# A change to a kernel

A Trainium2 kernel in raw Bass. Each change is traced through the code before it is run; then its result is given, and at the end why.

## The inputs

The reference program's inputs, by name, type and shape:

~~~text
L0_attn_x: float32 [4, 1024, 128]
L0_attn_W_in: float32 [128, 512]
L0_attn_conv_w: float32 [256, 4]
L0_attn_conv_b: float32 [256]
L0_attn_W_xproj: float32 [256, 40]
L0_attn_W_dt: float32 [8, 256]
L0_attn_b_dt: float32 [256]
L0_attn_A_log: float32 [256, 16]
L0_attn_D: float32 [256]
L0_attn_W_out: float32 [256, 128]
L0_ffn_wg: float32 [128, 8]
L0_ffn_w1: float32 [8, 128, 512]
L0_ffn_b1: float32 [8, 512]
L0_ffn_w2: float32 [8, 512, 128]
L0_ffn_b2: float32 [8, 128]
L1_attn_Wq: float32 [128, 128]
L1_attn_Wk: float32 [128, 128]
L1_attn_Wv: float32 [128, 128]
L1_attn_Wo: float32 [128, 128]
L1_attn_Wf1: float32 [128, 8]
L1_attn_Wf2: float32 [8, 128]
L1_attn_Wg1: float32 [128, 8]
L1_attn_Wg2: float32 [8, 128]
L1_attn_norm_weight: float32 [128]
L1_ffn_phi_w: float32 [2048, 128]
L1_ffn_phi_b: float32 [2048]
L1_ffn_expert_w: float32 [64, 128, 128]
L1_ffn_expert_b: float32 [64, 128]
~~~

## The kernel

This version passes the check below. Parts that the changes do not touch are left out, as marked.

~~~python
from contextlib import ExitStack
import numpy as np
import concourse.bass as bass
from concourse import mybir
F32 = mybir.dt.float32
BF16 = mybir.dt.bfloat16
U32 = mybir.dt.uint32
ALU = mybir.AluOpType
ACT = mybir.ActivationFunctionType
AX = mybir.AxisListType.X
P = 128
CHUNK = 512
EPS = 1e-5
LOWEST = -3.0e38
BATCH, TIME, D = 4, 1024, 128
TOKENS = BATCH * TIME
TILES = TOKENS // P
PER_BATCH = TIME // P
HALVES = TIME // CHUNK
CHUNKS = TOKENS // CHUNK
PER_CHUNK = CHUNK // P
E, K, H = 8, 2, 512
# ... lines 23 to 25 left out
ROW = D + 1
EC = CAP // CHUNK
FAR = float(1 << 20)
DI, DS, DCONV, RANK = 256, 16, 4, 8
DT = DI // P
# ... lines 31 to 40 left out
HW = SOFT // 2
NA = 5
GROUP = 4
# ... lines 44 to 46 left out
GROUPS = BATCH * DT
SCANS = GROUPS * DS
# ... lines 49 to 60 left out
def build(nc, a, out, disp, ytok, bvals, vrows):
    with ExitStack() as ctx:
# ... lines 63 to 65 left out
        def sem(name):
            if name not in sems:
                sems[name] = ctx.enter_context(nc.semaphore(name))
            return sems[name]
# ... lines 70 to 75 left out
        X = sb("X", [P, TILES, D])
        XN = sb("XN", [P, TILES, ROW])
        XT = sb("XT", [P, BATCH, CONV_PAD + TIME])
        ps = ctx.enter_context(nc.psum_tensor("ps", [P, 8, CHUNK], F32))
# ... lines 80 to 90 left out
        b2 = resident("b2", [P, E, D], a["L0_ffn_b2"].partition_broadcast(P))
# ... lines 92 to 98 left out
        W_out = resident("W_out", [P, DT, D], a["L0_attn_W_out"].rearrange("(k p) n -> p k n", p=P))
# ... lines 100 to 102 left out
        Wq = resident("Wq", [P, D], a["L1_attn_Wq"])
        Wk = resident("Wk", [P, D], a["L1_attn_Wk"])
        Wv = resident("Wv", [P, D], a["L1_attn_Wv"])
        Wo = resident("Wo", [P, D], a["L1_attn_Wo"])
        Wfg1 = resident("Wfg1", [P, P], a["h_Wfg1"])
        Wfg2 = resident("Wfg2", [P, 2, D], a["h_Wfg2"])
# ... lines 109 to 128 left out
        class Cut:
            def __init__(self):
                self.at = 0
            def __call__(self, shape, dt=F32):
# ... lines 133 to 135 left out
                assert self.at + words <= ARENA, (self.at + words, ARENA)
                t = arena[:, self.at:self.at + words]
                self.at += words
# ... lines 139 to 147 left out
        cut.at = ARENA - 6 * P
        setup_at = cut.at
# ... lines 150 to 155 left out
        w2s = cut([2, HB, D])
        dtile = cut([EC, PER_CHUNK, ROW])
        dT = stage
        hT = cut([EC, HB, CHUNK])
        yo = cut([YR, PER_CHUNK, D])
        yg = cut([TILES, K, D])
# ... lines 162 to 169 left out
        empty = cut([YR, PER_CHUNK])
        carry = cut([E])
        y_at = cut([YR * PER_CHUNK], U32)
        blank = yg[:, :, :, :].rearrange("p a b d -> p (a b d)")[:, 0:8 * ROW]
        diag_g = cut([K * TILES, P])
        assert cut.at <= setup_at, (cut.at, setup_at)
# ... lines 176 to 178 left out
        uc = cut([DT, BATCH, TIME])
# ... lines 180 to 188 left out
        cut.at = 0
# ... lines 190 to 197 left out
        cut.at += ODD
# ... lines 199 to 201 left out
        cut.at += 8 - ODD
# ... lines 203 to 214 left out
        We = cut([NEXP, D])
        Yt = cut([ST, D])
# ... lines 217 to 219 left out
        combine_at = cut.at
        eb = cut([ST, D])
        slots_at = cut.at
# ... lines 223 to 225 left out
        assert cut.at - combine_at == ST * CHUNK
        cut.at = combine_at
# ... lines 228 to 230 left out
        cut.at = NEXP * D
        Lc = cut([RING, HW])
        xts = cut([2, P])
        xns = cut([2, P])
        assert cut.at <= combine_at
        cut.at = slots_at
        Ed = cut([RING, HW])
        Dd = cut([RING, HW])
        mD = cut([RING, NH])
        sD = cut([RING, NH])
        rD = cut([RING, NH])
        mxC = cut([2, TILES, PSLOT])
        mCs = cut([TILES, 2 * PSLOT], BF16)
        flat = arena[:, 0:NEXP * D]
        t8 = flat[:, 0:4096].rearrange("p (a b) -> p a b", b=CHUNK)
        t4 = flat[:, 4096:6144].rearrange("p (a b) -> p a b", b=CHUNK)
        t2 = flat[:, 6144:7168].rearrange("p (a b) -> p a b", b=CHUNK)
        t1 = flat[:, 7168:7680]
        Rz = flat[:, 7680:8192]
# ... lines 250 to 255 stand in the diff
            return v - CHUNKS * s + (2 * CHUNKS - 2) * s + 1 if below(v, CHUNKS * s + 2) else 2 * (v - s)
        def less_m_count(s, v, t):
            return (ST - BY_PE[s]) * (v - CHUNKS * s - 2) + t - BY_PE[s] + 1 + s * (ST - BY_PE[0]) * (CHUNKS - 2)
        def done(m, c, j=0):
            fine = 4 * E // 2 - 2
            if isinstance(c, int) and c >= fine:
                return (fine + 2 * PER_CHUNK) * m + fine + PER_CHUNK * (c - fine) + j + 1
            return (fine + 2 * PER_CHUNK) * m + c + 1
        def below(i, n):
            return isinstance(i, int) and i < n
        def dispatch_loop(eng, units):
            units(0)
            units(1)
            with eng.Fori(2, UNITS // RING - 1) as i:
                units(i)
            units(UNITS // RING - 1)
        def stage_end(eng, k):
            eng.drain().then_inc(sem("stage"), 1)
            eng.wait_ge(sem("stage"), ENGINES * (k - 1))
        def hold(eng, s, value):
            eng.wait_ge(s, value)
            if not isinstance(value, int):
                eng.nop(nofuse=True)
# ... lines 279 to 288 left out
        def segments(n):
            at = {4: 0, 8: 4 * E, TILES: 12 * E}[n]
            return segs[:, at:at + n * E]
# ... lines 292 to 295 left out
        def _(sp_):
            def tokens_in(b):
                sp_.dma_start(X[:, PER_BATCH * b:PER_BATCH * (b + 1), :],
# ... lines 299 to 317 left out
            def experts(m, k):
                dsp = disp[m].rearrange("(e c j p) d -> p (e c) j d", c=EC, j=PER_CHUNK, p=P)
# ... lines 320 to 352 left out
                for r in range(YR):
                    sp_.wait_ge(sem(f"y_put{r}"), 16 * PER_CHUNK * E // 2 * (m + 1))
# ... lines 355 to 369 left out
            for g in range(SCANS):
# ... lines 371 to 374 left out
            sp_.wait_ge(sem("scan_sum"), SCANS)
# ... lines 376 to 390 left out
            for b in range(BATCH):
# ... lines 392 to 398 left out
                for v in range(HD):
                    n = HD * b + v
                    if n >= NB:
                        sp_.wait_ge(sem("scan_in"), SCANS + n + 1 - NB)
# ... lines 403 to 406 left out
            sp_.wait_ge(sem("ln_XT"), 8 * 6)
            soft(5, True)
            for c in range(CHUNKS):
                sp_.wait_ge(sem("s_add"), CHUNKS + c + 1)
                sp_.dma_start(out.rearrange("b (j p) d -> p (b j) d", p=P)[:, 4 * c:4 * (c + 1), :], X[:, 4 * c:4 * (c + 1), :])\
# ... lines 412 to 414 left out
        def _(pool):
# ... lines 416 to 419 left out
            for n in (PER_CHUNK, 2 * PER_CHUNK, TILES):
                pool.memset(segments(n).rearrange("p (e t) -> p e t", t=n)[:, :, 0:1], 0.0).then_inc(sem("ones"), 1)
            pool.memset(eps[:, :], EPS).then_inc(sem("ones"), 1)
            def experts(m, k):
                pool.wait_ge(sem("disp_zero"), 16 * (m + 1))
                for q, r, c0, c1 in [(0, r, *ROUTES[r]) for r in range(R - 1)] + [(1, R - 1, 0, CHUNKS)]:
                    hold(pool, sem("slots"), R * m + r + 1)
                    hold(pool, sem("ln_keep"), CHUNKS * m + c1)
                    for t in range(PER_CHUNK * c0, PER_CHUNK * c1):
# ... lines 429 to 435 left out
                def store(i, first, last=False):
                    for r in range(YR):
                        hold(pool, sem("y_out"), done(m, YR * i + r))
                        for j in range(PER_CHUNK):
                            if last and r >= 2 and j:
                                pool.wait_ge(sem("y_out"), done(m, YR * i + r, j))
                            pool.indirect_dma_start(
                                ytok[m], bass.IndirectOffsetOnAxis(ap=y_at[:, PER_CHUNK * r + j:PER_CHUNK * r + j + 1], axis=0),
# ... lines 444 to 452 left out
            pool.wait_ge(sem("l2"), done(0, 4 * E // 2 - 1, PER_CHUNK - 1))
            pool.memset(dts[:, :, :], 0.0).then_inc(sem("ones"), 1)
            def step_size(v):
                b, h = v // 2, v % 2
                pool.wait_ge(sem("sp3"), v + 1)
                for d in range(DT):
                    part = slice(CHUNK * d, CHUNK * (d + 1))
                    pool.tensor_tensor(dlt[d][:, b * TIME + CHUNK * h:b * TIME + CHUNK * (h + 1)], sp_relu[:, v % SP, part],
                                       sp_ln[:, v % SP, part], ALU.add).then_inc(sem("delta"), 1)
# ... lines 462 to 468 left out
            def output_term(g):
                hold(pool, sem("scan"), g + 1)
                hold(pool, sem("Cs"), g // 2 + 1)
                pool.tensor_tensor(w[g % NW], w[g % NW], Cs[:, g // 2 % 2, :], ALU.mult).then_inc(sem("term_pool"), 1)
# ... lines 473 to 478 left out
            for g in range(0, SCANS, 2):
                if g:
                    output_term(g - 1)
                if g + 2 < SCANS:
                    input_term(g + 2)
                    input_term(g + 3)
            output_term(SCANS - 1)
            pool.drain().then_inc(sem("stage"), 1)
            experts(1, 2)
            def soft(s, k, beside=None):
# ... lines 489 to 496 left out
                def shift(u, r):
# ... lines 498 to 500 left out
                    pool.tensor_tensor(Ed[:, r, PSLOT * NA:].rearrange("p (n q) -> p n q", q=PSLOT),
                                       Lc[:, r, PSLOT * NA:].rearrange("p (n q) -> p n q", q=PSLOT),
                                       over(mD[:, r, NA:], PSLOT), ALU.add).then_inc(sem("Es"), 1)
# ... lines 504 to 517 left out
            def product(n):
                b, v = n // HD, n % HD
                pool.wait_ge(sem(f"row_in{n % NB}"), 16 * (SCANS // NB + 2 + n // NB))
                if v == 0:
                    pool.wait_ge(sem("kq"), 4 * b + 2)
                if n >= NKV:
                    pool.wait_ge(sem("scan_sum"), SCANS + n + 1 - NKV)
                pool.tensor_tensor(kv[:, n % NKV, :], k_s[:, b % 2, :], vb[:, n % NB, :], ALU.mult).then_inc(sem("scan_in"), 1)
            def query_term(n):
                if n % HD == 0:
                    pool.wait_ge(sem("kq"), 4 * (n // HD + 1))
                pool.wait_ge(sem("scan"), SCANS + n + 1)
                pool.tensor_tensor(kv[:, n % NKV, :], kv[:, n % NKV, :], q_s[:, n // HD % 2, :], ALU.mult).then_inc(sem("term_pool"), 1)
# ... lines 531 to 551 left out
        def _(act):
            chain = Chain(act, "act_chain")
            act.preload_act_table_set("natural_log_exp_and_others")
            def ln_scale(n, c, ring=None):
                at = 4 * (c if ring is None else ring)
                hold(act, sem("ln_var"), 8 * n + c + 1)
                act.activation(ln_s[:, 6, at:at + 4], ln_s[:, 5, at:at + 4], ACT.Ln, bias=eps[:, :]).then_inc(sem("ln_ln"), 1)
                hold(act, sem("ln_ln"), 8 * n + c + 1)
                act.activation(ln_s[:, 7, at:at + 4], ln_s[:, 6, at:at + 4], ACT.Exp, scale=-0.5)\
                    .then_inc(sem("ln_rstd"), 1)
            def ln_copies(n, b, h, bank):
                c = 2 * b + h
                if n in KEPT:
                    hold(act, sem("ln_x"), 8 * n + c + 1)
                    act.activation(XN[:, ds(4 * c, 4), 0:D], stage[:, h, :].rearrange("p (j d) -> p j d", d=D),
                                   ACT.Copy).then_inc(sem("ln_keep"), 1)
                hold(act, sem("ln_T"), 8 * n + c + 1)
                rows = P - 1 if n == 3 else P
                act.activation(XT[0:rows, ds(b, 1), CONV_PAD + CHUNK * h:CONV_PAD + CHUNK * (h + 1)].rearrange("p a t -> p (a t)"),
                               pbank(bank)[0:rows, :], ACT.Copy).then_inc(sem("ln_XT"), 1)
            act.wait_ge(sem("ones"), 7)
            for c in range(CHUNKS):
                ln_scale(0, c)
                if c:
                    ln_copies(0, (c - 1) // 2, (c - 1) % 2, 0)
            ln_copies(0, BATCH - 1, 1, 0)
# ... lines 578 to 584 left out
            def first_taps(v, h):
                for d in range(DT):
                    hold(act, sem("u_sb"), DT * v + d + 1)
                    if not below(v, 1):
                        hold(act, sem("uc"), DT * (v - 1) + d + 1)
                    act.activation(cacc[:, d, :], tap(d, h, 0), ACT.Copy, scale=conv_w[:, d, 0:1]).then_inc(sem(f"tap{d}"), 1)
            def experts(m, k):
                hold(act, sem("gates"), 2 * m + 1)
                act.activation(g1[5], g1[4], ACT.Exp).then_inc(sem("g_exp"), 1)
                if m == 0:
                    act.wait_ge(sem("consts1"), 16 * len(loads[1]))
                    chain(act.activation(A_neg[:, :, :], A_log[:, :, :], ACT.Exp))
                    chain(act.activation(A_neg[:, :, :], A_neg[:, :, :], ACT.Copy, scale=-1.0))
                hold(act, sem("gates"), 2 * m + 2)
# ... lines 599 to 623 left out
                for c in range(CHUNKS):
# ... lines 625 to 627 left out
                    if c:
                        ln_copies(n, (c - 1) // 2, (c - 1) % 2, 4)
# ... lines 630 to 632 left out
                ln_copies(n, BATCH - 1, 1, 4)
# ... lines 634 to 637 left out
            def project(b, first):
                for h in range(HALVES):
# ... lines 640 to 649 left out
                    for d in range(DT):
                        hold(act, sem(f"conv{d}"), v + 1)
                        act.activation(uc[:, d, ds(b, 1), CHUNK * h:CHUNK * (h + 1)].rearrange("p a t -> p (a t)"), cacc[:, d, :],
                                       ACT.Silu, bias=conv_b[:, d:d + 1]).then_inc(sem("uc"), 1)
# ... lines 654 to 668 left out
            def decay(g):
                b, d, n = unit(g)
                if g >= 2:
                    hold(act, sem("scan"), g - 1)
                if g % (DT * DS) == 0:
                    act.wait_ge(sem("delta"), DT * 2 * (b + 1))
                act.activation(pbank(4 - 2 * (g % 2), 2), dlt[d][:, TIME * b:TIME * (b + 1)], ACT.Exp, scale=A_neg[:, d, n:n + 1])\
                    .then_inc(sem("dA"), 1)
            def output_gate(g):
                hold(act, sem("bc"), g)
                if g // 2 >= 2:
                    hold(act, sem("term_pool"), g // 2 - 1)
                else:
                    act.wait_ge(sem("delta"), DT * (CHUNKS - 1 + g // 2))
                act.activation(Cs[:, g // 2 % 2, :], pbank(0, 2), ACT.Copy).then_inc(sem("Cs"), 1)
            for v in range(CHUNKS - 1):
                softplus(v)
            decay(0)
            softplus(CHUNKS - 1)
            decay(1)
            for g in range(0, SCANS, 2):
                output_gate(g + 1)
                if g + 2 < SCANS:
                    decay(g + 2)
                    decay(g + 3)
            for c in range(CHUNKS):
                ln_scale(2, c)
                if c:
                    ln_copies(2, (c - 1) // 2, (c - 1) % 2, 6)
            ln_copies(2, BATCH - 1, 1, 6)
            stage_end(act, 2)
            for c in range(4):
                act.wait_ge(sem("phi_ps"), c + 1)
                act.activation(phiT[0:P - 1, CHUNK * c:CHUNK * (c + 1)], pbank(c)[0:P - 1, :], ACT.Copy).then_inc(sem("prepared"), 1)
            experts(1, 2)
            def soft(s, k, beside=None):
                base = UNITS * s
                def copy_xt(t, r):
                    if not below(t, 2):
                        hold(act, sem("L"), base + 2 * t - 2)
                    act.activation(xts[:, r, :], XT[:, ds(t // PER_BATCH, 1), ds(CONV_PAD + (P * t) % TIME, P)]
                                   .rearrange("p a t -> p (a t)"), ACT.Copy).then_inc(sem("xts"), 1)
                def copy_xn(t, r):
                    if not below(t, 2):
                        hold(act, sem("slotX"), base + 2 * t - 2)
                    act.activation(xns[:, r, :], XN[:, ds(t, 1), 0:D].rearrange("p a d -> p (a d)"),
                                   ACT.Copy).then_inc(sem("xns"), 1)
                def copy_L(u, r):
                    hold(act, sem("L"), base + u + 1)
                    if not below(u, RING):
                        hold(act, sem("Es"), base + u + 1 - RING)
# ... lines 720 to 758 left out
                def slots_root(h):
                    hold(act, sem("slot_v"), 2 * s + h + 1)
                    chain(act.activation(slotB[:, 1024 * h:1024 * (h + 1)], pbank(4 + 2 * h, 2), ACT.Ln, bias=eps[:, :]))
# ... lines 762 to 800 left out
                with act.Fori(1, CHUNKS // 2) as i:
                    for c in range(2):
# ... lines 803 to 806 left out
                        if s == 0:
                            ln_copies(4, i - 1, c, 7)
# ... lines 809 to 811 left out
                if s == 0:
                    ln_copies(4, BATCH - 1, 0, 7)
                    ln_scale(4, CHUNKS - 1, 1)
                    ln_copies(4, BATCH - 1, 1, 7)
# ... lines 816 to 846 left out
            def forget_bank(b):
                act.wait_ge(sem("fg"), 4 * b + 2)
                if b:
                    act.wait_ge(sem("scan"), SCANS + HD * b)
                act.activation(pbank(0, 2), f_s, ACT.Copy).then_inc(sem("f_bank"), 1)
            def query_bank(b):
                act.wait_ge(sem("kq"), 4 * (b + 1))
                if b:
                    act.wait_ge(sem("term_dve"), SCANS // 2 + len(BY_DVE) * b)
# ... lines 856 to 872 left out
            def ln_place(c):
                act.wait_ge(sem("ln_shift"), c + 1)
                for t in range(PER_CHUNK * c, PER_CHUNK * (c + 1)):
                    ins = act.activation(XN[:, t, 0:D], X[:, t, :], ACT.Identity, bias=ln_s[:, 0, t:t + 1], scale=ln_s[:, 7, t:t + 1])
                ins.then_inc(sem("ln_x"), 1)
            def ln_turned(c):
                act.wait_ge(sem("ln_T"), 8 * 5 + c + 1)
                act.activation(XT[0:P - 1, c // 2, CONV_PAD + CHUNK * (c % 2):CONV_PAD + CHUNK * (c % 2 + 1)],
                               pbank(6 + c % 2)[0:P - 1, :], ACT.Copy)\
                    .then_inc(sem("ln_XT"), 1)
# ... lines 883 to 930 left out
            act.wait_ge(sem("scan_in"), SCANS + HD * BATCH)
            soft(1, 5, last_batch)
        @block.vector
        def _(dve):
            chain = Chain(dve, "dve_chain")
            dve.memset(zero[:, :], 0.0)
            dve.memset(blank, 0.0).then_inc(sem("prepared"), 1)
            chain(dve.memset(XT[:, :, 0:CONV_PAD], 0.0))
            def ln_statistics(n, c, ring=None):
                at = 4 * (c if ring is None else ring)
                for j in range(PER_CHUNK):
                    ins = dve.bn_stats(stats[:, at + j, :], X[:, ds(4 * c + j, 1), :].rearrange("p a b -> p (a b)"))
                ins.then_inc(sem("ln_step"), 1)
                hold(dve, sem("ln_step"), 8 * n + c + 1)
                for t in range(at, at + PER_CHUNK):
                    ins = dve.bn_aggr(ln_s[:, 4:6, t], stats[:, t, :])
                ins.then_inc(sem("ln_var"), 1)
            def ln_apply(n, c, h):
                v = 8 * n + c
                dve.wait_ge(sem("ln_rstd"), v + 1)
                if not (isinstance(v, int) and v < 2):
                    dve.wait_ge(sem("ln_T"), v - 1)
                    if n in KEPT and not (isinstance(c, int) and c < 2):
                        dve.wait_ge(sem("ln_keep"), 8 * KEPT.index(n) + c - 1)
                at = 4 * (h if n == 4 else c)
                for j in range(PER_CHUNK):
                    ins = dve.tensor_scalar(stage[:, h, D * j:D * (j + 1)], X[:, ds(4 * c + j, 1), :].rearrange("p a d -> p (a d)"),
                                            ln_s[:, 4, at + j:at + j + 1], ln_s[:, 7, at + j:at + j + 1], ALU.subtract, ALU.mult)
                ins.then_inc(sem("ln_x"), 1)
# ... lines 960 to 963 left out
            def choose(m, r, q=0):
                c0, c1 = ROUTES[r] if q == 0 else (0, CHUNKS)
                ts = slice(PER_CHUNK * c0, PER_CHUNK * c1)
                n = PER_CHUNK * (c1 - c0)
# ... lines 968 to 972 left out
                chain(dve.tensor_reduce(g1[q][:, ts], src, AX, ALU.max))
                chain(dve.tensor_tensor(g8[0][:, ts, :], src, over(g1[q][:, ts], E), ALU.is_equal))
                chain(dve.tensor_tensor(g8[1][:, ts, :], g8[0][:, ts, :], revb, ALU.mult))
                chain(dve.tensor_reduce(rank[:, q, ts], g8[1][:, ts, :], AX, ALU.max))
                dve.tensor_tensor(mq, g8[1][:, ts, :], over(rank[:, q, ts], E), ALU.is_equal).then_inc(sem("masks"), 1)
                dve.wait_ge(sem("masks"), R * m + r + 1)
                if q == 0:
                    chain(dve.scalar_tensor_tensor(g8[2][:, ts, :], mq, LOWEST, src, ALU.mult, ALU.add))
            def locate(m, r, q=0):
                c0, c1 = ROUTES[r] if q == 0 else (0, CHUNKS)
                ts = slice(PER_CHUNK * c0, PER_CHUNK * c1)
                n = PER_CHUNK * (c1 - c0)
# ... lines 985 to 988 left out
                chain(dve.tensor_tensor_scan(incl[:, 0:n * E], segments(n), pbank(5)[:, TILES * E:TILES * E + n * E], 0.0,
                                             ALU.mult, ALU.add))
                chain(dve.tensor_tensor(here, incl[:, 0:n * E].rearrange("p (e t) -> p t e", t=n),
                                        pbank(5)[:, 0:n * E].rearrange("p (t e) -> p t e", e=E), ALU.add))
                if r:
                    chain(dve.tensor_tensor(here, here, carry.unsqueeze(1).to_broadcast([P, n, E]), ALU.add))
                    chain(dve.tensor_tensor(carry, carry, by_e[:, :, n - 1], ALU.add))
                else:
                    chain(dve.tensor_copy(carry, by_e[:, :, n - 1]))
                chain(dve.tensor_tensor(here, here, mq, ALU.mult))
                dve.tensor_scalar(base[:, q, ts], rank[:, q, ts], -float(CAP), float(SLOTS - 1), ALU.mult, ALU.add)
                chain(dve.tensor_reduce(place[:, q, ts], here, AX, ALU.add))
                dve.tensor_scalar(far[:, q, ts], place[:, q, ts], CAP + 0.5, FAR, ALU.is_gt, ALU.mult)
                chain(dve.tensor_tensor(slot[:, q, ts], place[:, q, ts], base[:, q, ts], ALU.add))
                dve.tensor_tensor(put_at[:, TILES * q + PER_CHUNK * c0:TILES * q + PER_CHUNK * c1], slot[:, q, ts], far[:, q, ts],
                                  ALU.add).then_inc(sem("slots"), 1)
            def number_rows():
                chain(dve.tensor_copy(XN[:, :, D], row_id[:, :]))
# ... lines 1007 to 1012 left out
            for c in range(CHUNKS):
                if c % 2 == 0:
                    dve.wait_ge(sem(f"row_in{c // 2}"), 16)
                ln_statistics(0, c)
                if c == 1:
                    dve.wait_ge(sem("consts0"), 16 * len(loads[0]))
                    chain(dve.tensor_scalar(tri[:, :], tri_f, -1.0, None, ALU.add))
# ... lines 1020 to 1023 left out
                if c:
                    ln_apply(0, c - 1, (c - 1) % 2)
                if c in CHOOSE:
                    choose(0, CHOOSE[c])
            ln_apply(0, CHUNKS - 1, 1)
            route_rest(0)
            def derive():
# ... lines 1031 to 1036 left out
                chain(dve.memset(one_row[:, :], 0.0))
# ... lines 1038 to 1040 left out
                for dst, src in ((identb, ident[:, :]), (row32, row32_f)):
                    chain(dve.tensor_copy(dst[:, :], src))
                chain(dve.memset(row128[:, :], 0.0))
                for j in range(EPT):
                    chain(dve.tensor_copy(row128[0:64, 32 * j:32 * (j + 1)], row32[0:64, :]))
            dve.wait_ge(sem("ones"), 4)
            def experts(m, k):
                d21, e2, den, gt1, gt2 = g1[4], g1[5], g1[6], g1[7], g1[8]
                ok = g64[1].rearrange("p (a b) -> p a b", b=TILES)
                dve.tensor_tensor(d21, g1[1], g1[0], ALU.subtract).then_inc(sem("gates"), 1)
                chain(dve.tensor_scalar(ok, place, CAP + 0.5, None, ALU.is_lt))
                dve.wait_ge(sem("g_exp"), m + 1)
                chain(dve.tensor_scalar(den, e2, 1.0, None, ALU.add))
                chain(dve.reciprocal(gt1, den))
                chain(dve.tensor_tensor(gt2, e2, gt1, ALU.mult))
                for q, g in enumerate((gt1, gt2)):
                    chain(dve.scalar_tensor_tensor(gate[:, q, :], g, 0.5, ok[:, q, :], ALU.mult, ALU.mult))
                dve.nop().then_inc(sem("gates"), 1)
                if m == 0:
                    derive()
                for g in range(TILES // PUT):
                    dve.wait_ge(sem(f"put{g}"), 16 * PUT * (K * m + 1))
                    ids = XN[:, PUT * g:PUT * (g + 1), D]
                    dve.tensor_scalar(ids, ids, 1.0, None, ALU.add).then_inc(sem("second"), 1)
                sbase = 16 * m
                def places(v, r, loaded, used):
                    rows = dtile[:, r % 2, :, D]
                    dve.wait_ge(sem(f"d_in{r % 2}"), 16 * loaded)
                    if not below(used, 1):
                        dve.wait_ge(sem(f"y_put{r}"), 16 * PER_CHUNK * used)
                    dve.tensor_scalar(empty[:, r, :], rows, 0.5, FAR, ALU.is_lt, ALU.mult).then_inc(sem("empty"), 1)
                    dve.wait_ge(sem("empty"), v + 1)
                    dve.scalar_tensor_tensor(y_at[:, PER_CHUNK * r:PER_CHUNK * (r + 1)], rows, -1.0, empty[:, r, :], ALU.add, ALU.add)\
                        .then_inc(sem("y_at"), 1)
                def add_bias(n, r, e):
                    dve.wait_ge(sem("l2"), done(m, n))
                    dve.tensor_tensor(yo[:, r, :, :], pbank(6 + r % 2).rearrange("p (j d) -> p j d", d=D),
                                      b2[:, ds(e, 1), :].to_broadcast([P, PER_CHUNK, D]), ALU.add).then_inc(sem("y_out"), 1)
                def add_bias_by_tile(n, r):
                    for j in range(PER_CHUNK):
                        dve.wait_ge(sem("l2"), done(m, n, j))
                        dve.tensor_tensor(yo[:, r, j, :], LAST_BANKS[n % 2][j][:, 0:D], b2[:, E - 1, :], ALU.add)\
                            .then_inc(sem("y_out"), 1)
                def chunks(i, first, last=False):
                    for r in range(YR):
                        p, c = r // 2, r % 2
                        v = sbase + 4 * i + r
                        for hb in (1, 3):
                            dve.wait_ge(sem("l1"), HB * v + hb + 1)
                            dve.tensor_scalar(hT[:, c, hb, :], pbank(2 + hb),
                                              b1[:, ds(2 * i + p, 1), hb:hb + 1].rearrange("p a b -> p (a b)"), 0.0,
                                              ALU.add, ALU.max).then_inc(sem("hT_dve"), 1)
# ... lines 1093 to 1104 left out
                if m == 0:
                    chain(dve.memset(u_pad[:, :, 0:CONV_PAD], 0.0))
                    dve.nop().then_inc(sem("prepared"), 1)
                for grp in range(TILES // GROUP):
                    dve.wait_ge(sem("y_sum"), 8 * m + grp + 1)
                    xb = X[:, GROUP * grp:GROUP * (grp + 1), :]
                    dve.tensor_tensor(xb, xb, pbank(2 + grp % 2).rearrange("p (j d) -> p j d", d=D), ALU.add)\
                        .then_inc(sem("gated"), 1)
                    dve.wait_ge(sem("gated"), 8 * m + grp + 1)
                    ln_statistics(2 * m + 1, grp)
                    if grp:
                        ln_apply(2 * m + 1, grp - 1, (grp - 1) % 2)
                ln_apply(2 * m + 1, CHUNKS - 1, 1)
# ... lines 1118 to 1131 left out
            def project(b, first):
                for h in range(HALVES):
                    v = 2 * b + h
                    for j in range(1, DCONV):
                        for d in range(DT):
                            dve.wait_ge(sem(f"tap{d}"), 3 * v + j)
                            dve.scalar_tensor_tensor(cacc[:, d, :], tap(d, h, j), conv_w[:, d, j:j + 1], cacc[:, d, :],
                                                     ALU.mult, ALU.add).then_inc(sem(f"conv{d}" if j == DCONV - 1 else f"tap{d}"), 1)
# ... lines 1140 to 1142 left out
            def magnitude(v):
# ... lines 1144 to 1149 left out
                dve.scalar_tensor_tensor(sp_ln[:, v % SP, :], sp_relu[:, v % SP, :], -2.0, x, ALU.mult, ALU.add).then_inc(sem("sp1"), 1)
# ... lines 1151 to 1154 left out
            dve.wait_ge(sem("uc"), DT * CHUNKS)
            dve.wait_ge(sem("delta"), DT * (CHUNKS - 2))
            def steps_times_u(q):
                b, d = q // DT, q % DT
                dve.tensor_tensor(dtu[:, q % 2, :], dlt[d][:, TIME * b:TIME * (b + 1)], uc[:, d, b, :], ALU.mult)\
                    .then_inc(sem("dtu"), 1)
            def spread_steps_times_u(q):
# ... lines 1162 to 1164 left out
                dve.tensor_tensor(dtu[:, q % 2, :], pbank(0, 2), uc[:, d, b, :], ALU.mult).then_inc(sem("dtu"), 1)
            def scan(g):
                dve.wait_ge(sem("dA"), g + 1)
                dve.wait_ge(sem("scan_in"), g + 1)
                dve.tensor_tensor_scan(w[g % NW], pbank(4 - 2 * (g % 2), 2), w[g % NW], 0.0, ALU.mult, ALU.add)\
                    .then_inc(sem("scan"), 1)
            def output_term(g):
                dve.wait_ge(sem("scan"), g + 1)
                dve.wait_ge(sem("bc"), g + 2)
                dve.tensor_tensor(w[g % NW], w[g % NW], pbank(0, 2), ALU.mult).then_inc(sem("term_dve"), 1)
            def gated(q):
                b, d = q // DT, q % DT
                dve.wait_ge(sem("scan_sum"), DS * (q + 1))
                dve.tensor_tensor(uc[:, d, b, :], pbank(6, 2), zs[:, d, b, :], ALU.mult).then_inc(sem("yz"), 1)
            dve.wait_ge(sem("zs"), DT * CHUNKS)
            steps_times_u(0)
            steps_times_u(1)
            for g in range(0, SCANS, 2):
                q = g // DS
                scan(g)
                if q and g % DS == 6 and q + 1 < GROUPS:
                    spread_steps_times_u(q + 1)
                scan(g + 1)
# ... lines 1188 to 1205 stand in the diff
            route_rest(1)
            stage_end(dve, 2)
            experts(1, 2)
            def soft(s, k, beside=None):
                base = UNITS * s
                def maxima(u, t, r):
                    dve.wait_ge(sem("Lc"), u + 1)
                    if not below(u, RING):
                        dve.wait_ge(sem("Es"), u + 1 - RING)
                    dve.tensor_reduce(mD[:, r, :], Lc[:, r, :].rearrange("p (n q) -> p n q", q=PSLOT), AX, ALU.max, negate=True)\
                        .then_inc(sem("mD"), 1)
                    dve.tensor_reduce(mxC[:, r % 2, ds(t, 1), :].rearrange("p a q -> p (a q)"),
                                      pbank(2 * (r % 2), 2).rearrange("p (n q) -> p q n", q=PSLOT), AX, ALU.max)\
                        .then_inc(sem("mxC"), 1)
                def sums(u, r):
                    dve.wait_ge(sem("Ed"), u + 1)
                    dve.tensor_reduce(sD[:, r, NA:], Ed[:, r, PSLOT * NA:].rearrange("p (n q) -> p n q", q=PSLOT), AX, ALU.add)\
                        .then_inc(sem("sD"), 1)
                    dve.wait_ge(sem("sD"), u + 1)
# ... lines 1225 to 1236 left out
                chain(dve.tensor_tensor(mxC[:, 0, :, :], mxC[:, 0, :, :], mxC[:, 1, :, :], ALU.max))
                chain(dve.tensor_scalar(mCs[:, :, 0:PSLOT], mxC[:, 0, :, :], -1.0, None, ALU.mult))
# ... lines 1239 to 1254 left out
                for g in range(4):
# ... lines 1256 to 1258 left out
                    dve.tensor_tensor(Yt[:, 4 * g:4 * (g + 1), :], pbank(4 + g).rearrange("p (s h) -> p s h", h=D),
                                      eb[:, 4 * g:4 * (g + 1), :], ALU.add).then_inc(sem("Yt"), 1)
                base = CHUNKS * s
                def tree(v, c):
                    ec = Ec[c]
                    for j, (dst, lo, hi) in enumerate(((t8[:, 0:4, :], ec[:, 0:4, :], ec[:, 4:8, :]),
# ... lines 1265 to 1271 left out
                        dve.tensor_tensor(dst, lo, hi, ALU.add).then_inc(sem("tree"), 1)
# ... lines 1273 to 1278 left out
                def residual(v, i2, c):
                    dve.wait_ge(sem("y_tok"), v + 1)
                    xb = X[:, ds(8 * i2 + 4 * c, 4), :]
                    dve.scalar_tensor_tensor(xb, pbank(6).rearrange("p (j d) -> p j d", d=D), 0.5, xb, ALU.mult, ALU.add)\
                        .then_inc(sem("s_add"), 1)
                    if s == 0:
                        dve.wait_ge(sem("s_add"), v + 1)
                        ln_statistics(4, 2 * i2 + c, c)
                def less_m(v, c):
                    dve.wait_ge(sem("token_rows"), sums_count(s, v) - 1)
                    dve.wait_ge(sem("yT_ps"), v - 1)
                    for t in range(BY_PE[s], ST):
                        dve.wait_ge(sem("LT"), ST * v + t + 1)
                        dve.tensor_tensor(Ec[c][:, t, :], pbank(t % 4), mS, ALU.add).then_inc(sem("less_m"), 1)
# ... lines 1293 to 1296 left out
                with dve.Fori(1, CHUNKS // 2) as i:
                    for c in range(2):
# ... lines 1299 to 1305 left out
                        if s == 0:
                            ln_apply(4, 2 * (i - 1) + c, c)
# ... lines 1308 to 1312 left out
                for c in range(2):
                    residual(v - 1 + c, CHUNKS // 2 - 1, c)
                    if s == 0:
                        ln_apply(4, CHUNKS - 2 + c, c)
# ... lines 1317 to 1325 left out
            def scan(n):
# ... lines 1327 to 1329 left out
                dve.wait_ge(sem("scan_in"), SCANS + n + 1)
                dve.tensor_tensor_scan(kv[:, n % NKV, :], pbank(0, 2), kv[:, n % NKV, :], 0.0, ALU.mult, ALU.add)\
                    .then_inc(sem("scan"), 1)
            def query_term(n):
                dve.wait_ge(sem("scan"), SCANS + n + 1)
                dve.wait_ge(sem("q_bank"), n // HD + 1)
                dve.tensor_tensor(kv[:, n % NKV, :], kv[:, n % NKV, :], pbank(2, 2), ALU.mult).then_inc(sem("term_dve"), 1)
            def gated(y):
                dve.wait_ge(sem("scan_sum"), SCANS + HD * (y + 1))
                dve.tensor_tensor(og[:, y % 2, :], g_s[:, y % 2, :], pbank(4, 2), ALU.mult).then_inc(sem("og"), 1)
            def attended(c):
                dve.wait_ge(sem("a_out"), c + 1)
                xb = X[:, 4 * c:4 * (c + 1), :]
                dve.tensor_tensor(xb, xb, pbank(6 + c % 2).rearrange("p (j d) -> p j d", d=D), ALU.add).then_inc(sem("a_add"), 1)
                dve.wait_ge(sem("a_add"), c + 1)
                ln_statistics(5, c)
# ... lines 1346 to 1351 left out
            for b in range(BATCH):
                n = HD * b
                scan(n)
# ... lines 1355 to 1357 left out
                scan(n + 1)
                scan(n + 2)
# ... lines 1360 to 1363 left out
                scan(n + 3)
# ... lines 1365 to 1367 left out
                scan(n + 4)
                scan(n + 5)
                scan(n + 6)
                scan(n + 7)
# ... lines 1372 to 1385 left out
        def _(pe):
            pe.wait_ge(sem("ones"), 7)
            pe.wait_ge(sem("consts0"), 16 * len(loads[0]))
            def ln_turn(n, c, h, bank):
                v = 8 * n + c
                pe.wait_ge(sem("ln_x"), v + 1)
                if not (isinstance(v, int) and v == 0):
                    pe.wait_ge(sem("ln_XT"), v)
                for j in range(PER_CHUNK):
                    ins = pe.transpose(pbank(bank)[:, P * j:P * (j + 1)], stage[:, h, P * j:P * (j + 1)], ident[:, :])
                ins.then_inc(sem("ln_T"), 1)
            def gates(m, c):
                r = [c < c1 for c0, c1 in ROUTES].index(True)
                pe.wait_ge(sem("ln_XT"), 16 * m + c + 1)
                if r >= 2:
                    pe.wait_ge(sem("slots"), R * m + r - 1)
                for t in range(PER_CHUNK * c, PER_CHUNK * (c + 1)):
                    b, j = t // PER_BATCH, t % PER_BATCH
                    ins = pe.matmul(pbank((7, 4)[r % 2])[:, E * t:E * (t + 1)], XT[:, b, CONV_PAD + P * j:CONV_PAD + P * (j + 1)],
                                    wg[:, :], start=True, stop=True)
                if c + 1 == ROUTES[r][1]:
                    ins.then_inc(sem("logits"), 1)
            def count(m, r, q=0):
                c0, c1 = ROUTES[r] if q == 0 else (0, CHUNKS)
                at = slice(PER_CHUNK * c0 * E, PER_CHUNK * c1 * E)
                n = PER_CHUNK * (c1 - c0) * E
                pe.wait_ge(sem("masks"), R * m + r + 1)
                if r:
                    pe.wait_ge(sem("slots"), R * m + r)
# ... lines 1415 to 1422 stand in the diff
                    if c + 1 in CHOOSE:
                        count(m, CHOOSE[c + 1])
                    if c == CHUNKS - 1:
                        count(m, 3)
                    gates(m, c)
                count(m, 4)
                count(m, R - 1, 1)
            stream(0, lambda c: ln_turn(0, c, c % 2, 0))
            def xt(b, h, shift=0):
                return XT[:, ds(b, 1), CONV_PAD + CHUNK * h - shift:CONV_PAD + CHUNK * (h + 1) - shift].rearrange("p a t -> p (a t)")
            def project_u(v, b, h):
                for d in range(DT):
                    if not below(v, 1):
                        pe.wait_ge(sem("u_sb"), DT * (v - 1) + d + 1)
                    pe.matmul(pbank(d), W_in[:, P * d:P * (d + 1)], xt(b, h), start=True, stop=True).then_inc(sem("u_ps"), 1)
            def experts(m, k):
                base = 16 * m
                def turn(v, c, loaded):
                    pe.wait_ge(sem(f"d_in{c}"), 16 * loaded)
                    if not (isinstance(v, int) and v < 2):
                        pe.wait_ge(sem("dT"), v - 1)
                    for j in range(PER_CHUNK):
                        ins = pe.transpose(pbank(c)[:, P * j:P * (j + 1)], dtile[:, c, j, 0:D], ident[:, :])
# ... lines 1446 to 1453 left out
                def layer2(v, c, p, by_tile=False):
# ... lines 1455 to 1458 left out
                    for j in range(PER_CHUNK):
                        if by_tile and j == PER_CHUNK - 1:
                            pe.wait_ge(sem("y_out"), done(m, v - base - 1))
                        y = LAST_BANKS[c][j][:, 0:D] if by_tile else pbank(6 + c)[:, P * j:P * (j + 1)]
# ... lines 1463 to 1470 left out
                turn(base, 0, 8 * m + 1)
                def chunks(i, first, last=False):
                    for p in range(2):
                        for c in range(EC):
# ... lines 1475 to 1478 left out
                            if not (last and p == 1 and c == 1):
                                turn(v + 1, 1 - c, 8 * m + 2 * i + p + 1 + c)
# ... lines 1481 to 1500 left out
                for c in range(CHUNKS):
                    if c + 2 < CHUNKS:
                        weigh(c + 2)
                    ln_turn(2 * m + 1, c, c % 2, 4)
                    if c == 5 and m == 0:
                        pe.wait_ge(sem("ln_XT"), CHUNKS + 1)
# ... lines 1507 to 1510 left out
            def project(b, first):
                for h in range(HALVES):
# ... lines 1513 to 1515 left out
                    else:
                        if first:
                            pe.wait_ge(sem("ln_XT"), 2 * CHUNKS)
# ... lines 1519 to 1526 left out
            def low_rank(v, b, h):
                pe.wait_ge(sem("uc"), DT * (v + 1))
                if not below(v, 2):
                    pe.wait_ge(sem("bc_rest"), v - 1)
                for d in range(DT):
                    pe.matmul(pbank(6 + h)[0:LOW, :], W_bc3[:, d, :],
                              uc[:, d, ds(b, 1), CHUNK * h:CHUNK * (h + 1)].rearrange("p a t -> p (a t)"), start=(d == 0), stop=False)
# ... lines 1534 to 1553 left out
            def spread(g):
                b, d, n = unit(g)
                if g % 2:
                    if g > 1:
                        pe.wait_ge(sem("term_dve"), g // 2)
# ... lines 1559 to 1562 left out
                                    BCs[0:96, TIME * b + CHUNK * h:TIME * b + CHUNK * (h + 1)], start=True, stop=True)
                ins.then_inc(sem("bc"), 1)
            def skip(q):
                b, d = q // DT, q % DT
                if q:
                    pe.wait_ge(sem("yz"), q)
                for h in range(HALVES):
                    pe.matmul(pbank(6 + h), diag_D[:, d, :], uc[:, d, b, CHUNK * h:CHUNK * (h + 1)], start=True, stop=False)
            def add(g):
                pe.wait_ge(sem("term_pool" if g % 2 else "term_dve"), g // 2 + 1)
                for h in range(HALVES):
                    ins = pe.matmul(pbank(6 + h), ident[:, :], w[g % NW][:, CHUNK * h:CHUNK * (h + 1)],
                                    start=False, stop=(g % DS == DS - 1))
                ins.then_inc(sem("scan_sum"), 1)
            def step_sizes(q):
                b, d = q // DT, q % DT
                pe.wait_ge(sem("term_dve"), (DS * (q - 1) + 6) // 2)
                pe.wait_ge(sem("delta"), DT * CHUNKS)
                for h in range(HALVES):
                    ins = pe.matmul(pbank(h), ident[:, :], dlt[d][:, TIME * b + CHUNK * h:TIME * b + CHUNK * (h + 1)],
# ... lines 1583 to 1588 stand in the diff
                spread(g + 1)
                if g:
                    if g % DS == 2:
# ... lines 1592 to 1615 stand in the diff
                pe.matmul(pbank(c), center[:, :], phiT[:, CHUNK * c:CHUNK * (c + 1)], start=True, stop=True).then_inc(sem("phi_ps"), 1)
            pe.wait_ge(sem("prepared"), PHI_FOLDED)
            experts(1, 2)
            def soft(s, k, beside=None):
                base = UNITS * s
                pe.wait_ge(sem("consts1"), 16 * (len(loads[1]) + 2))
                pe.wait_ge(sem("x_one"), 16 * (s + 1))
                def logits(u, t, r):
                    h = r % 2
                    if h == 0:
                        pe.wait_ge(sem("xts"), TILES * s + t + 1)
                    if not below(u, 2):
                        pe.wait_ge(sem("Lc"), u - 1)
                        pe.wait_ge(sem("mxC"), u - 1)
                    for c in range(2):
                        at = HW * h + CHUNK * c
                        ins = pe.matmul(pbank(2 * h + c), xts[:, r // 2, :], phiT[:, at:at + CHUNK], start=True, stop=True)
                    ins.then_inc(sem("L"), 1)
                def gather(u, t, r, start, stop):
                    h = r % 2
# ... lines 1636 to 1662 left out
                for h in range(2):
                    pe.wait_ge(sem("clipped"), 2 * s + h + 1)
                    for c in range(2):
                        at = 1024 * h + CHUNK * c
                        ins = pe.matmul(pbank(4 + 2 * h + c), mean_w[:, :], slotX[:, at:at + CHUNK], start=True, stop=True)
                    ins.then_inc(sem("slot_m"), 1)
                def slot_squares(h):
                    pe.wait_ge(sem("slot_sq"), 2 * s + h + 1)
                    for c in range(2):
                        at = 1024 * h + CHUNK * c
                        ins = pe.matmul(pbank(4 + 2 * h + c), mean_w[:, :], slotB[:, at:at + CHUNK], start=True, stop=True)
# ... lines 1674 to 1713 left out
                def turn_y(v, early):
# ... lines 1715 to 1717 left out
                    for j in range(PER_CHUNK):
# ... lines 1719 to 1729 left out
                with pe.Fori(1, CHUNKS // 2) as i:
                    for c in range(2):
# ... lines 1732 to 1736 left out
                        if s == 0:
                            ln_turn(4, 2 * (i - 1) + c, c, 7)
                combine(base + CHUNKS - 1, 1, False)
                turn_y(base + CHUNKS - 1, False)
                if s == 0:
                    for c in range(2):
                        ln_turn(4, CHUNKS - 2 + c, c, 7)
# ... lines 1744 to 1768 left out
            def mean_square(y):
                for h in range(HALVES):
# ... lines 1771 to 1773 left out
                    else:
                        pe.wait_ge(sem("ln_XT"), 8 * 5 + 4 * (y - 2) + h + 1)
                    pe.matmul(pbank(6 + h), head_mean[:, :], sq[:, h, :], start=True, stop=True).then_inc(sem("ms"), 1)
            def project_heads(y):
                for h in range(HALVES):
                    pe.wait_ge(sem("nrm"), 2 * y + h + 1)
                    if y == 2:
                        pe.wait_ge(sem("ln_XT"), 8 * 5 + 2 + h + 1)
                    for j in range(PER_CHUNK):
# ... lines 1783 to 1785 left out
            def turn(y):
                for h in range(HALVES):
# ... lines 1788 to 1793 left out
                    for j in range(PER_CHUNK):
                        ins = pe.transpose(pbank(6 + h)[:, P * j:P * (j + 1)], XN[:, 4 * c + j, 0:D], ident[:, :])
                    ins.then_inc(sem("ln_T"), 1)
            def sum_heads(n):
                b, v = n // HD, n % HD
                if v in BY_DVE:
                    pe.wait_ge(sem("term_dve"), SCANS // 2 + len(BY_DVE) * b + BY_DVE.index(v) + 1)
                else:
                    pe.wait_ge(sem("term_pool"), SCANS // 2 + len(BY_POOL) * b + BY_POOL.index(v) + 1)
# ... lines 1803 to 1816 left out
            for b in range(BATCH):
# ... lines 1818 to 1835 left out
                else:
                    turn(1)
# ... lines 1838 to 1845 left out
                if b == 2:
                    turn(0)
# ... lines 1848 to 1850 left out
            def last_batch(r):
                if r == 2:
                    turn(2)
# ... lines 1854 to 1856 left out
                if r == 4:
                    turn(3)
                    pe.wait_ge(sem("ln_XT"), 8 * 6)
# ... lines 1860 to 1879 left out
def kernel(**inputs):
# ... lines 1881 to 1890 left out
    arrays["h_Wfg2"] = np.zeros((P, 2, D), arr["L1_attn_Wf2"].dtype)
# ... lines 1892 to 1904 left out
    out = nc.dram_tensor("out_x", (BATCH, TIME, D), F32, kind="ExternalOutput").ap()
    disp = [nc.dram_tensor(f"slot_inputs{m}", (SLOTS, ROW), F32, kind="Internal").ap() for m in range(2)]
    ytok = [nc.dram_tensor(f"token_outputs{m}", (K * TOKENS, D), F32, kind="Internal").ap() for m in range(2)]
    bvals = nc.dram_tensor("input_gates", (DS, TOKENS), F32, kind="Internal").ap()
    vrows = nc.dram_tensor("value_rows", (BATCH, D, TIME), F32, kind="Internal").ap()
# ... lines 1910 to 1912 left out
~~~

## The check

Each version is built for the chip and then run in the instruction-level simulator with its race detector on. The run must end, and the outputs must be finite and agree with the reference within bounds. A version can fail by a data race, a semaphore race, a deadlock, NaN or inf, wrong values, a read of memory that it has not written, or a refusal by the build. The simulator fills memory that was never written with NaN and refuses most reads of bytes that still belong to an earlier tile.

## Change 1, to the kernel above

~~~diff
--- before.py
+++ after.py
@@ -250,6 +250,8 @@
         def pbank(i, n=1):
             return ps[:, i, :] if n == 1 else ps[:, i:i + n, :].rearrange("p a b -> p (a b)")
         LAST_BANKS = [[pbank(i) for i in (6, 0, 1, 7)], [pbank(i) for i in (2, 3, 4, 5)]]
+        def projected(c):
+            return pbank(c % 4 if c else 4)
         def over(t, n):
             return t.unsqueeze(2).to_broadcast([t.shape[0], t.shape[1], n])
         def sums_count(s, v):
@@ -1188,18 +1190,22 @@
                 output_term(g)
                 if q and g % DS == 0:
                     gated(q - 1)
+            def add_and_measure(c):
+                dve.wait_ge(sem("m_out"), c + 1)
+                xb = X[:, 4 * c:4 * (c + 1), :]
+                chain(dve.tensor_tensor(xb, xb, projected(c).rearrange("p (j d) -> p j d", d=D), ALU.add))
+                dve.nop().then_inc(sem("m_add"), 1)
+                ln_statistics(2, c)
+            add_and_measure(0)
+            ln_apply(2, 0, 0)
+            add_and_measure(1)
             gated(GROUPS - 1)
             number_rows()
-            for c in range(CHUNKS):
-                dve.wait_ge(sem("m_out"), c + 1)
-                xb = X[:, 4 * c:4 * (c + 1), :]
-                chain(dve.tensor_tensor(xb, xb, pbank(c % 4).rearrange("p (j d) -> p j d", d=D), ALU.add))
-                dve.nop().then_inc(sem("m_add"), 1)
-                ln_statistics(2, c)
+            for c in range(2, CHUNKS):
+                add_and_measure(c)
                 if c in LOCATE:
                     locate(1, LOCATE[c])
-                if c:
-                    ln_apply(2, c - 1, (c - 1) % 2)
+                ln_apply(2, c - 1, (c - 1) % 2)
                 if c in CHOOSE:
                     choose(1, CHOOSE[c])
             ln_apply(2, CHUNKS - 1, 1)
@@ -1415,8 +1421,8 @@
                 pe.matmul(pbank(5)[:, 0:n], tri[:, :], mask[:, q, at], start=True, stop=True)
                 pe.matmul(pbank(5)[:, TILES * E:TILES * E + n], onesb[:, :], mask[:, q, at].rearrange("p (t e) -> p e t", e=E),
                           start=True, stop=True).then_inc(sem("counts"), 1)
-            def stream(m, turn, ahead=None):
-                for c in range(CHUNKS):
+            def stream(m, turn, ahead=None, start=0):
+                for c in range(start, CHUNKS):
                     if ahead:
                         ahead(c)
                     turn(c)
@@ -1583,6 +1589,18 @@
                                     start=True, stop=True)
                 ins.then_inc(sem("step_ps"), 1)
                 pe.wait_ge(sem("dtu"), q + 1)
+            def project_out(c):
+                if c == 4:
+                    pe.wait_ge(sem("ln_XT"), 8 * 2 + 1)
+                if c >= 4:
+                    pe.wait_ge(sem("m_add"), c - 3)
+                for j in range(PER_CHUNK):
+                    t = PER_CHUNK * c + j
+                    at = P * (t % PER_BATCH)
+                    for d in range(DT):
+                        ins = pe.matmul(projected(c)[:, P * j:P * (j + 1)], uc[:, d, t // PER_BATCH, at:at + P], W_out[:, d, :],
+                                        start=(d == 0), stop=(d == DT - 1))
+                ins.then_inc(sem("m_out"), 1)
             for g in range(0, SCANS, 2):
                 if g >= DS and g % DS == 6 and g // DS + 1 < GROUPS:
                     step_sizes(g // DS + 1)
@@ -1592,24 +1610,20 @@
                         skip(g // DS)
                     add(g - 2)
                 spread(g)
+                if g == SCANS - 2:
+                    pe.wait_ge(sem("scan"), SCANS - 1)
+                    project_out(0)
                 if g:
                     add(g - 1)
+            pe.wait_ge(sem("term_dve"), SCANS // 2)
+            project_out(1)
             add(SCANS - 2)
+            ln_turn(2, 0, 0, 0)
             add(SCANS - 1)
+            project_out(2)
             pe.wait_ge(sem("yz"), GROUPS)
-            def project_out(c):
-                if c >= 4:
-                    pe.wait_ge(sem("m_add"), c - 3)
-                for j in range(PER_CHUNK):
-                    t = PER_CHUNK * c + j
-                    at = P * (t % PER_BATCH)
-                    for d in range(DT):
-                        ins = pe.matmul(pbank(c % 4)[:, P * j:P * (j + 1)], uc[:, d, t // PER_BATCH, at:at + P], W_out[:, d, :],
-                                        start=(d == 0), stop=(d == DT - 1))
-                ins.then_inc(sem("m_out"), 1)
-            for c in range(3):
-                project_out(c)
-            stream(1, lambda c: ln_turn(2, c, c % 2, 6), lambda c: project_out(c + 3) if c + 3 < CHUNKS else None)
+            gates(1, 0)
+            stream(1, lambda c: ln_turn(2, c, c % 2, 6), lambda c: project_out(c + 2) if c + 2 < CHUNKS else None, 1)
             stage_end(pe, 2)
             pe.wait_ge(sem("consts1"), 16 * (len(loads[1]) + 1))
             for c in range(4):
~~~

### Trace

1. Diff by hunk, no judgement.
 - New `projected(c)`: bank 4 for c = 0, otherwise bank c % 4.
 - Vector: `add_and_measure(c)` wraps the wait on `m_out`, the add into X, `m_add` and `ln_statistics(2, c)`. Chunks 0 and 1, with `ln_apply(2, 0, 0)`, move ahead of `gated(GROUPS - 1)` and `number_rows()`. The loop now starts at 2.
 - `stream` gains `start=0`.
 - PE: `project_out` moves up, writes `projected(c)`, and gains a wait on `ln_XT` >= 17 at c == 4.
 - PE: `project_out(0)` goes inside trip g = 126 after a wait `scan` >= 127. `project_out(1)` follows a wait `term_dve` >= 64. `ln_turn(2, 0, 0, 0)` (bank 0) sits between `add(126)` and `add(127)`. `project_out(2)` follows `add(127)`.
 - PE: after `yz` >= GROUPS come `gates(1, 0)` and `stream(..., 1)`, whose turns use bank 6.
 - No hunk touches the Scalar engine block.

2. Constants: GROUPS = 4 * 2 = 8, SCANS = 8 * 16 = 128, CHUNKS = 8, PER_CHUNK = 4.

3. Is bank 4 free for `project_out(0)`? `decay(g)` writes `pbank(4 - 2 * (g % 2), 2)`: banks 4 and 5 for even g, 2 and 3 for odd g. The last even g is 126. Its reader is `scan(126)`, which raises `scan` to 127. `pe.wait_ge(sem("scan"), SCANS - 1)` waits for exactly that, and no later `decay` uses bank 4.

4. Are the `uc` operands final? Chunks 0 and 1 are batch 0, groups q = 0 and 1. `gated(q)` rewrites `uc[:, d, b, :]` in place. `skip(7)`, at g = 114, has waited `yz` >= 7, so groups 0 to 6 are final before g = 126. Only batch 3, d = 1 is pending, and chunks 0 to 3 do not read it. Chunks 6 and 7 come after `yz` >= 8. This holds.

5. Is bank 1 free for `project_out(1)`, and bank 0 for the turn? The readers of `pbank(0, 2)` are `output_gate(127)` on ACT and `output_term(126)` on Vector. The latter waits `bc` >= 128 and raises `term_dve` to 64. In trip 126 PE issues `spread(127)` and then `spread(126)`. The line between that lets `spread(126)` overwrite the bank is partly left out, but `output_term(126)` reads the last spread. `pe.wait_ge(sem("term_dve"), SCANS // 2)` covers that reader.

6. Bank 2 for `project_out(2)`: its last user is `scan(127)`. `add(127)` waits `term_pool` >= 64, and pool's `output_term(127)` waits `scan` >= 128 first. PE is therefore past that scan.

7. Progress around the join. Vector finishes trip 126 with `output_term(126)`, then `add_and_measure(0)` waits `m_out` >= 1. PE gives it after `scan` >= 127, which Vector has already raised. `add_and_measure(1)` needs `m_out` 2, given after `term_dve` 64, also already raised. `ln_apply(2, 0, 0)` waits `ln_rstd` >= 17 from ACT's `ln_scale(2, 0)` after `ln_var` 17. PE's turn then waits `ln_x` >= 17 and `ln_XT` >= 16, and neither depends on later PE work. No cycle appears here.

8. Who reads the transposed chunk 0? `ln_turn(2, 0, 0, 0)` writes `pbank(0)` and raises `ln_T` from 16 to 17. The consumer on ACT is `ln_copies(2, (c - 1) // 2, (c - 1) % 2, 6)`. At c = 1 that is `ln_copies(2, 0, 0, 6)`, which waits `ln_T` >= 17 and then copies `pbank(bank)[0:rows, :]` with bank = 6. The producer used bank 0 and the consumer reads bank 6, and no printed line remaps chunk 0.

9. What is in bank 6 then? `skip` and `add` accumulate into `pbank(6 + h)`, so bank 6 holds the group 7 sum. PE order is `add(126)`, `ln_turn(2, 0, 0, 0)`, `add(127)`. `add(127)` writes bank 6 after waiting only `term_pool` >= 64.

10. Could something order ACT's read of bank 6 after `add(127)`? Before the read, ACT runs `ln_scale(2, 0)` and `ln_scale(2, 1)`, waiting `ln_var` 17 and 18. Value 18 comes from `add_and_measure(1)`, which needs `m_out` 2 from `project_out(1)`. That precedes `add(127)` on PE. Vector issues `add_and_measure(1)` before `gated(7)`, so `gated(7)`'s wait `scan_sum` >= 128 does not feed ACT either. `ln_T` 17 comes from the turn, also before `add(127)`. If `KEPT` holds 2, `ln_x` >= 17 is earlier still.

11. Could the opposite order hold, the read before the write? ACT raises `ln_XT` to 17 after the copy. PE first waits for 17 in `gates(1, 0)`, after `add(127)`. `term_pool` 64 comes from pool, whose `output_term(127)` needs `Cs` 64 from `output_gate(127)`, earlier on ACT than the copy. So neither direction is ordered: PE writes bank 6, partitions 0 to 127, while ACT may read it. The Trainium skill's PSUM page states that a TensorE write and a ScalarE read on one bank and quadrant collide with an error, and that waits must guard by bank.

12. A second pair: `gated(7)` on Vector reads `pbank(6, 2)` with no order against ACT's copy of bank 6. It is the same conflict, between two readers.

13. Even with favourable timing, XT for chunk 0 would get scan sums instead of normalised tokens. Gates and experts would then be wrong, which would be a values failure met later.

14. Remaining places. `project_out(4)` writes bank 0 after `ln_XT` >= 17 and `m_add` >= 1, whose chunk 0 sum used bank 4. `project_out(5)` uses bank 1 after `m_add` 2. `gates(1, 0)` writes bank 7 (if r = 0) after `yz` 8, when `gated(7)` has read it. The keys of `LOCATE` and `CHOOSE` are left out, so whether the skipped `count` and `choose` slots for c < 2 matter cannot be read. The early use of `stage` rests on lines left out.

15. Weighing: the mismatch of bank 0 against bank 6 is certain, since the ACT lines are printed and not in the diff. Its first consequence is an unordered ACT read of bank 6 against PE's `add(127)`, which the race detector should report. Wrong values would follow only if it did not. The forecast is a data race on PSUM bank 6.

Verdict before the run: it fails with a data race (chance of passing: 3 in 100).

### Result

The version failed with a data race.

~~~text
PsumBankConflict: PSUM bank conflict (core 0): Activation READ(ps) and the earlier PE WRITE(ps) both use PSUM bank 6, partitions 0-31, and nothing orders them: the earlier instruction is PE instruction #1187 and engine Activation is only synchronized with PE instructions through #1186.
Prior Instruction I-11258 :  PE Matmult wait:S[term_pool]>=64 out=[dt.float32@ps_set+3072:[[4096, 128], [1, 512]]] in=[dt.float32@c_phiT_set+1024:[[2048, 128], [1, 512]], dt.float32@c_ident_set:[[128, 128], [1, 128]]] start_tensor_calc=False stop_tensor_calc=True tile_size=(128, 128) tile_position=(0, 0) 
Current Instruction I-3741 : ACT Activation wait:S[ln_T]>=17 out=[dt.float32@XT_set+3:[[4108, 128], [1, 512]]] in=[dt.float32@ps_set+3072:[[4096, 128], [1, 512]], 0, 1, 0] func=ActivationFunctionType.Copy  update:S[ln_XT]++1
~~~

## Trying a fix

Step 8 found this fault. The message's ACT read is `ln_copies(2, 0, 0, 6)` (`ln_T` >= 17, offset 3072, bank 6); its PE write is the first-half matmul of `add(127)` (`term_pool` >= 64). The consumer must read bank 0, where `ln_turn(2, 0, 0, 0)` writes; chunks 1 to 7 stay on bank 6.

~~~diff
--- before.py
+++ after.py
@@ -697,5 +697,5 @@
                 ln_scale(2, c)
                 if c:
-                    ln_copies(2, (c - 1) // 2, (c - 1) % 2, 6)
+                    ln_copies(2, (c - 1) // 2, (c - 1) % 2, 6 if c > 1 else 0)
             ln_copies(2, BATCH - 1, 1, 6)
             stage_end(act, 2)
~~~

ACT now copies bank 0 after the turn's `ln_T` 17. The next PE write there, `project_out(4)`, waits `ln_XT` >= 17, and the gates on chunk 0 wait for the same count. Bank 6 is turned into only after `yz` >= 8. No count changes. The remaining risk is a second fault in left-out lines: the guard of `spread(126)`, or keys of `LOCATE` and `CHOOSE` below 2. Both look unlikely. Chance of passing: 88 in 100.

The patched version passed the check.

The run confirms that the copy of chunk 0 no longer meets `add(127)` in bank 6 and that outputs stay within bounds; it was not run on a chip. The patch cures the fault: ACT reads the bank that was turned, with no wait added. It gives up none of the change, and the printed code shows no other place to mend. The forecast's doubts about `spread(126)`, `LOCATE` and `CHOOSE` rested on left-out lines; no fault showed there.

## Why change 1 failed

The deciding rule, given by the Trainium skill's PSUM page, is that two engines' accesses to one bank and quadrant must be ordered. By the code, the call that consumes a chunk must also name the bank its producer wrote. Before the change the turn of chunk 0 wrote bank 6 after `yz` >= GROUPS, so its `ln_T` increment followed every scan sum and `gated(7)`'s read there.

On a chip. A chip would be harmed too. By that page, overlapping accesses raise an error and colliding reads mostly get wrong data. By the code, bank 6 holds scan sums instead of chunk 0 under any timing.

The trace in hindsight. The trace's forecast was right: step 8 found the mismatch of banks, and steps 9 to 11 showed that neither order is enforced. These deciding steps hold. Recounted: `ln_T` 8 * 2 + 1 = 17, `term_pool` 127 // 2 + 1 = 64, `skip(7)` at g = 7 * 16 + 2 = 114. The read pair of step 12 and the wrong values of step 13 were not reported separately, since the run stopped at the first conflict; the patched version has neither, because chunk 0 is read from bank 0. Step 14 left `LOCATE`, `CHOOSE` and `stage` open on left-out lines, and step 5 left part of `spread` open; the patched version met no fault there in the simulator.

To carry over. When one call of a helper is moved to another PSUM bank, check that the engine consuming that chunk names the same bank, and that every other engine's use of the same quadrants of that bank is ordered before or after the read.
